# A change to a kernel

A Trainium2 kernel in raw Bass. Each change is traced through the code before it is run; then its result is given, and at the end why.

## The inputs

From the reference program:

~~~python
kernel_name = 'mk_seq_postln_d1_jaxref_r8_ddb7d6'
~~~

The reference program's inputs, by name, type and shape:

~~~text
L0_attn_x: float32 [2, 1024, 128]
L0_attn_norm_m_w: float32 [128]
L0_attn_in_proj_w: float32 [512, 128]
L0_attn_conv_w: float32 [256, 1, 4]
L0_attn_conv_b: float32 [256]
L0_attn_x_proj_w: float32 [33, 256]
L0_attn_dt_w: float32 [256, 1]
L0_attn_dt_b: float32 [256]
L0_attn_A_log: float32 [256, 16]
L0_attn_D_skip: float32 [256]
L0_attn_out_proj_w: float32 [128, 256]
L0_attn_norm_attn_w: float32 [128]
L0_attn_q_w: float32 [128, 128]
L0_attn_k_w: float32 [64, 128]
L0_attn_v_w: float32 [64, 128]
L0_attn_o_w: float32 [128, 128]
L0_attn_norm_ffn_w: float32 [128]
L0_attn_gate_w: float32 [341, 128]
L0_attn_up_w: float32 [341, 128]
L0_attn_down_w: float32 [128, 341]
L0_ffn_w1: float32 [128, 512]
L0_ffn_b1: float32 [512]
L0_ffn_w2: float32 [512, 128]
L0_ffn_b2: float32 [128]
~~~

## The kernel

This version passes the check below. Parts that the changes do not touch are left out, as marked.

~~~python
import concourse.bass as bass
from concourse import mybir
from contextlib import ExitStack
BATCH, SEQ, D = 2, 1024, 128
DI, NSTATE, DCONV = 256, 16, 4
HEADS, KV, HD = 4, 2, 32
FFN, MLP = 341, 512
CT = 512
NC = SEQ // CT
NH = DI // 128
NS, DS = 4, 32
NG, DG = NSTATE // NS, DI // DS
QT = SEQ // 128
FM = [128, 128, FFN - 256]
MM = MLP // 128
EPS_RMS, EPS_LN = 1e-6, 1e-5
W_COLS = {"in": 512, "xp": 2 * 33, "nm": 1, "na": 1, "nf": 1, "cb": 2, "dtw": 2, "dtb": 2, "dsk": 2,
          "b1": 4, "alog": 32, "out": 256, "q": 128, "k": 64, "v": 64, "o": 128, "gate": FFN,
          "up": FFN, "down": 384, "w1": 512, "w2": 512}
C_COLS = {"ident": 128, "center": 128, "mean": 128, "selD": 128, "selB": 128, "selC": 128, "sum": 32,
          "mask": 128, "ones": 128}
def offsets(cols):
    at, out = 0, {}
    for name, n in cols.items():
        out[name] = (at, n)
        at += n
    return out, at
W_AT, W_ALL = offsets(W_COLS)
C_AT, C_ALL = offsets(C_COLS)
W_FIRST = W_AT["out"][0]
SIGNALS = {
# ... lines 32 to 35 left out
    "brep_ready": 8, "crep_ready": 8, "b_stored": 8, "c_stored": 8,
    "drep_ready": 8, "durep_ready": 8, "decay_ready": 64, "drive_ready": 64, "state_ready": 64,
    "hc_ready": 64, "hc_summed": 64, "yskip_ready": 4, "y_ready": 4,
    "outproj_ready": 2, "h1_ready": 2, "xn2_ready": 2, "qk_ready": 2, "v_ready": 2, "qk_stored": 2, "v_stored": 2,
    "scores_ready": 32, "max_ready": 32, "probs_ready": 32, "rden_ready": 32, "probsn_ready": 32,
    "pt_ready": 36, "pt_even_stored": 18, "pt_odd_stored": 18, "pv_ready": 36, "attn_stored": 8,
    "oproj_ready": 2, "h2_ready": 2, "xn3_ready": 2,
    "gateup_ready": 6, "gtanh_ready": 6, "gsilu_ready": 6, "swiglu_ready": 6,
    "down_ready": 2, "h3_ready": 2, "sum_ready": 2, "centered_ready": 2, "ln1_ready": 2,
# ... lines 45 to 47 left out
def build(nc, x, wts, cst, convw, b2, out):
    fp32, bf16 = mybir.dt.float32, mybir.dt.bfloat16
    ALU, ACT, AX = mybir.AluOpType, mybir.ActivationFunctionType, mybir.AxisListType
    LN_EXP = "natural_log_exp_and_others"
    ctx = ExitStack()
    with ctx:
        def sb(name, shape, dt=fp32):
            return ctx.enter_context(nc.sbuf_tensor(name, shape, dt))
        def sem(name):
            return ctx.enter_context(nc.semaphore(name))
        w_sb = sb("w_sb", [128, W_ALL])
        c_sb = sb("c_sb", [128, C_ALL])
        def W(name, a=0, b=None):
            at, n = W_AT[name]
            return w_sb[:, at + a:at + (n if b is None else b)]
        def C(name):
            at, n = C_AT[name]
            return c_sb[:, at:at + n]
# ... lines 66 to 81 left out
        identb = sb("identb", [128, 128], bf16)
        maskb = sb("maskb", [128, 128], bf16)
# ... lines 84 to 86 left out
        log_sb = sb("log_sb", [128, NC, CT])
        rstd_sb = sb("rstd_sb", [128, NC, CT])
# ... lines 89 to 93 left out
        e_sb = sb("e_sb", [128, NC, NH, CT])
        l_sb = sb("l_sb", [128, NC, NH, CT])
        delta_sb = sb("delta_sb", [128, NC, NH, CT])
        du_sb = sb("du_sb", [128, NC, NH, CT])
        brep_sb = sb("brep_sb", [128, NC, NG, CT])
        crep_sb = sb("crep_sb", [128, NC, NG, CT])
        NDEC, NDRV, NST, NHC = 6, 4, 12, 4
        decay_sb = sb("decay_sb", [128, NDEC, CT])
        drive_sb = sb("drive_sb", [128, NDRV, CT])
        state_sb = sb("state_sb", [128, NST, CT])
        hc_sb = sb("hc_sb", [128, NHC, CT])
        y_sb = dt_sb
        convw_sb = decay_sb[:, 0:2, :].rearrange("p a t -> p (a t)").rearrange("p (j d) -> p j d", j=DCONV)
        v_sb, th_sb = drive_sb, state_sb[:, 0:4, :]
        u_sb, r_sb = hc_sb[:, 0:2, :], hc_sb[:, 2:4, :]
        pt_sb = decay_sb[:, 0:2, :]
        out_sb = decay_sb[:, 2:4, :].rearrange("p a t -> p (a t)").rearrange("p (t d) -> p t d", t=QT)
        h1_sb = zs_sb[:, 0, :, :].rearrange("p a t -> p (a t)")
        xn2_sb = e_sb[:, 0, :, :].rearrange("p a t -> p (a t)")
        q_sb = e_sb[:, 1, :, :].rearrange("p a t -> p (a t)")
        k_sb = l_sb[:, 0, :, :].rearrange("p a t -> p (a t)")
        vt_sb = sb("vt_sb", [128, QT, KV * HD])
        probs_sb = [brep_sb[:, :, :, :].rearrange("p c g t -> p (c g t)"),
                    crep_sb[:, :, :, :].rearrange("p c g t -> p (c g t)")]
        negmax_sb = sb("negmax_sb", [128, QT * HEADS])
        den_sb = sb("den_sb", [128, QT * HEADS])
        rden_sb = sb("rden_sb", [128, QT * HEADS])
        attn_sb = l_sb[:, 1, :, :].rearrange("p a t -> p (a t)")
        h2_sb = du_sb[:, 0, :, :].rearrange("p a t -> p (a t)")
        swi_sb = brep_sb[:, :, 0:3, :]
        s_sb = delta_sb[:, 0, :, :]
# ... lines 125 to 131 left out
        ps = ctx.enter_context(nc.psum_tensor("ps", [128, 8 * CT], fp32))
        def bank(k, a=0, b=CT, rows=slice(0, 128)):
            return ps[rows, k * CT + a:k * CT + b]
        DU_BANK = [2, 6]
        BC_BANK = [6, 4]
        MEANSQ = [4, 5, 6, 7, 6, 7, 6, 7]
        loaded = sem("loaded")
        rest_loaded = sem("rest_loaded")
        consts_loaded = sem("consts_loaded")
# ... lines 141 to 144 left out
        S = {name: sem(name) for name in SIGNALS}
        def turns(b):
            def wait(eng, name, k):
                eng.wait_ge(S[name], b * SIGNALS[name] + k)
            return wait
        block = ctx.enter_context(nc.Block())
        N_SETUP_DVE = 3
        @block.sync
        def _(sp):
            sp.dma_start(x_sb[:, :], x[:, 0:SEQ]).then_inc(x_loaded, 16)
            sp.dma_start(c_sb[:, :], cst).then_inc(consts_loaded, 16)
            sp.dma_start(w_sb[:, 0:W_FIRST], wts[:, 0:W_FIRST]).then_inc(loaded, 16)
            sp.dma_start(convw_sb[:, :, :].rearrange("p j d -> p (j d)"),
                         convw.to_broadcast([128, DCONV * DI])).then_inc(loaded, 16)
            sp.dma_start(w_sb[:, W_FIRST:], wts[:, W_FIRST:]).then_inc(rest_loaded, 16)
            sp.dma_start(b2_sb[:, :], b2).then_inc(out_free, 16)
            for b in range(BATCH):
                if b + 1 < BATCH:
                    sp.wait_ge(S["sum_ready"], NC * (b + 1))
                    sp.dma_start(x_sb[:, :], x[:, (b + 1) * SEQ:(b + 2) * SEQ]).then_inc(x_loaded, 16)
                sp.wait_ge(S["out_ready"], b + 1)
                sp.dma_start(out[:, b * QT:(b + 1) * QT, :], out_sb[:, :, :]).then_inc(out_free, 16)
            sp.wait_ge(out_free, 16 + 16 * BATCH)
        @block.gpsimd
        def _(pool):
# ... lines 170 to 194 left out
            nc.gpsimd.tensor_copy(identb[:, :], C("ident"))
# ... lines 196 to 212 left out
        def _(act):
            act.wait_ge(setup_pool, 1)
            def squares(src, k):
                nc.scalar.activation(sq_sb[:, k % 2, :], src, ACT.Square).then_inc(S["square_ready"], 1)
            def rstd(wait, k, eps):
                wait(act, "meansq_ready", k + 1)
                nc.scalar.activation(log_sb[:, k % 2, :], bank(MEANSQ[k]), ACT.Ln,
                                     bias=eps_sb[:, eps:eps + 1]).then_inc(S["log_ready"], 1)
                wait(act, "log_ready", k + 1)
                nc.scalar.activation(rstd_sb[:, k % 2, :], log_sb[:, k % 2, :], ACT.Exp,
                                     scale=-0.5).then_inc(S["rstd_ready"], 1)
            with act.Fori(0, BATCH) as b:
# ... lines 225 to 250 left out
                for c in range(NC):
                    wait(act, "xproj_ready", c + 1)
                    nc.scalar.activation(bc_sb[:, c, :], bank(BC_BANK[c]), ACT.Copy).then_inc(S["bc_ready"], 1)
                    wait(act, "dtpre_ready", 2 * c + 2)
                    nc.scalar.activation(l_sb[:, c, :, :], dt_sb[:, c, :, :], ACT.Abs).then_inc(S["abs_ready"], 1)
                    wait(act, "abs_ready", c + 1)
                    nc.scalar.activation(e_sb[:, c, :, :], l_sb[:, c, :, :], ACT.Exp,
                                         scale=-1.0).then_inc(S["expabs_ready"], 1)
                    wait(act, "expabs_ready", c + 1)
                    nc.scalar.activation(l_sb[:, c, :, :], e_sb[:, c, :, :], ACT.Ln,
                                         bias=C("ones")[:, 0:1]).then_inc(S["log1p_ready"], 1)
                for k in range(NC * NG):
                    wait(act, "brep_ready", k + 1)
                    nc.scalar.activation(brep_sb[:, k // NG, k % NG, :], bank(2 * (k % 2)),
                                         ACT.Copy).then_inc(S["b_stored"], 1)
                act.wait_ge(out_free, 16 * b + 16)
                wait(act, "nega_ready", 1)
                for i in range(64):
# ... lines 269 to 274 left out
                    nc.scalar.activation(decay_sb[:, i % NDEC, :], bank(s), ACT.Exp,
                                         scale=nega_sb[:, col:col + 1]).then_inc(S["decay_ready"], 1)
                for c in range(NC):
                    wait(act, "h1_ready", c + 1)
                    squares(h1_sb[:, c * CT:(c + 1) * CT], 2 + c)
                    rstd(wait, 2 + c, 0)
                for c in range(NC):
                    wait(act, "qk_ready", c + 1)
                    nc.scalar.activation(q_sb[:, c * CT:(c + 1) * CT], bank(2 * c), ACT.Copy)
                    nc.scalar.activation(k_sb[:, c * CT:(c + 1) * CT], bank(2 * c + 1),
                                         ACT.Copy).then_inc(S["qk_stored"], 1)
                def transposed(t):
                    wait(act, "pt_ready", t + 1)
                    if t >= 2:
                        wait(act, "pv_ready", t - 1)
                    nc.scalar.activation(pt_sb[:, t % 2, :], bank(4 + t % 2),
                                         ACT.Copy).then_inc(S["pt_even_stored"], 1)
                for i in range(QT + 1):
                    for pair in range(2):
                        for h in (2 * pair, 2 * pair + 1) if i < QT else ():
                            n = i * HEADS + h
                            K = (i + 1) * 128
                            wait(act, "max_ready", n + 1)
                            nc.scalar.activation(probs_sb[i % 2][:, h * SEQ:h * SEQ + K],
                                                 ps[:, (h % 2) * 2 * CT:(h % 2) * 2 * CT + K], ACT.Exp,
                                                 bias=negmax_sb[:, n:n + 1],
                                                 accum_out=den_sb[:, n:n + 1]).then_inc(S["probs_ready"], 1)
                        for t in tiles_of(i - 1, pair):
                            if t % 2 == 0:
                                transposed(t)
                    if i >= 1:
                        wait(act, "pv_ready", first_tile(i))
                        nc.scalar.activation(attn_sb[:, (i - 1) * 128:i * 128],
                                             bank(6 + (i - 1) % 2, 0, 128),
                                             ACT.Copy).then_inc(S["attn_stored"], 1)
                for c in range(NC):
                    wait(act, "h2_ready", c + 1)
                    squares(h2_sb[:, c * CT:(c + 1) * CT], 4 + c)
                    rstd(wait, 4 + c, 0)
                act.preload_act_table_set("exp_and_others")
                for u in range(6):
# ... lines 316 to 319 left out
                    nc.scalar.activation(th_sb[rows, u % 4, :], bank(2 * (u % 2), rows=rows), ACT.Tanh,
                                         scale=0.5).then_inc(S["gtanh_ready"], 1)
                act.preload_act_table_set(LN_EXP)
                for c in range(NC):
# ... lines 324 to 327 left out
                for u in range(8):
                    m = u % MM
                    wait(act, "mlp_ready", u + 1)
                    nc.scalar.activation(gelu_sb[:, u // MM, m, :], bank(u % 4), ACT.Gelu,
                                         bias=W("b1", m, m + 1)).then_inc(S["gelu_ready"], 1)
                act.preload_act_table_set(LN_EXP)
                wait(act, "meanvar_ready", 8)
                nc.scalar.activation(lv_sb[:, :], mv_sb[:, :, 1], ACT.Ln,
                                     bias=eps_sb[:, 1:2]).then_inc(S["logvar_ready"], 1)
                wait(act, "logvar_ready", 1)
                nc.scalar.activation(rs2_sb[:, :], lv_sb[:, :], ACT.Exp,
                                     scale=-0.5).then_inc(S["rstd2_ready"], 1)
        @block.vector
        def _(dve):
            dve.wait_ge(loaded, 32)
            nc.vector.tensor_scalar(win_sb[:, :], W("in"), W("nm"), None, ALU.mult).then_inc(setup_dve, 1)
            nc.vector.tensor_scalar(cbh_sb[:, :], W("cb"), 0.5, None, ALU.mult).then_inc(setup_dve, 1)
            dve.wait_ge(setup_dve, 2)
            for j in range(DCONV):
                last = nc.vector.tensor_tensor(wconv_sb[:, j, :], win_sb[:, 0:DI], convw_sb[:, j, :], ALU.mult)
            last.then_inc(setup_dve, 1)
            assert N_SETUP_DVE == 3
            def c_spread(wait, k):
                wait(dve, "crep_ready", k + 1)
                nc.vector.tensor_copy(crep_sb[:, k // NG, k % NG, :], bank(2 * (k % 2) + 1)).then_inc(S["c_stored"], 1)
            with dve.Fori(0, BATCH) as b:
                wait = turns(b)
# ... lines 355 to 368 left out
                wait(dve, "a_ready", 1)
                nc.vector.tensor_scalar(nega_sb[:, :], a_sb[:, :], -1.0, None, ALU.mult).then_inc(S["nega_ready"], 1)
                for c in range(NC):
                    wait(dve, "xproj_ready", c + 1)
# ... lines 373 to 396 left out
                def drive(i):
                    _, c, ng, s = scan_tile(i)
                    if ng == 0:
                        wait(dve, "durep_ready", i // 8 + 1)
                    if i == 0:
                        wait(dve, "b_stored", NG * NC)
                    if i >= NDRV:
                        wait(dve, "state_ready", i - NDRV + 1)
                    nc.vector.tensor_tensor(drive_sb[:, i % NDRV, :], bank(DU_BANK[i // 8 % 2] + s), brep_sb[:, c, ng, :],
                                            ALU.mult).then_inc(S["drive_ready"], 1)
                def finish_y(k):
                    h, c = k // NC, k % NC
                    wait(dve, "hc_summed", 32 * h + 8 * c + 24)
                    nc.vector.scalar_tensor_tensor(out=y_sb[:, c, h, :], in0=xs_sb[:, c, h, :],
                                                   scalar=dskh_sb[:, h:h + 1], in1=bank(4 + c), op0=ALU.mult,
                                                   op1=ALU.add).then_inc(S["yskip_ready"], 1)
                    wait(dve, "yskip_ready", k + 1)
                    nc.vector.tensor_tensor(y_sb[:, c, h, :], y_sb[:, c, h, :], zs_sb[:, c, h, :],
                                            ALU.mult).then_inc(S["y_ready"], 1)
# ... lines 416 to 435 left out
                for c in range(NC):
                    wait(dve, "outproj_ready", c + 1)
                    nc.vector.tensor_tensor(h1_sb[:, c * CT:(c + 1) * CT], x_sb[:, c * CT:(c + 1) * CT], bank(c),
                                            ALU.add).then_inc(S["h1_ready"], 1)
                for c in range(NC):
                    wait(dve, "rstd_ready", 2 + c + 1)
                    nc.vector.tensor_tensor(xn2_sb[:, c * CT:(c + 1) * CT], h1_sb[:, c * CT:(c + 1) * CT],
                                            rstd_sb[:, c, :], ALU.mult).then_inc(S["xn2_ready"], 1)
                for c in range(NC):
                    wait(dve, "v_ready", c + 1)
                    nc.vector.tensor_copy(vt_sb[:, 4 * c:4 * c + 4, :].rearrange("p a n -> p (a n)"),
                                          bank(4 + c, 0, 256)).then_inc(S["v_stored"], 1)
                def transposed(t):
                    wait(dve, "pt_ready", t + 1)
                    if t >= 2:
                        wait(dve, "pv_ready", t - 1)
                    nc.vector.tensor_copy(pt_sb[:, t % 2, :], bank(4 + t % 2)).then_inc(S["pt_odd_stored"], 1)
                def normalize(i, h):
                    n, K = i * HEADS + h, (i + 1) * 128
                    p = probs_sb[i % 2][:, h * SEQ:h * SEQ + K]
                    wait(dve, "rden_ready", n + 1)
                    nc.vector.tensor_scalar(p, p, rden_sb[:, n:n + 1], None, ALU.mult).then_inc(S["probsn_ready"], 1)
                def reciprocals(i, pair):
                    for h in (2 * pair, 2 * pair + 1):
                        n = i * HEADS + h
                        wait(dve, "probs_ready", n + 1)
                        nc.vector.reciprocal(rden_sb[:, n:n + 1], den_sb[:, n:n + 1]).then_inc(S["rden_ready"], 1)
                    for h in (2 * pair, 2 * pair + 1):
                        normalize(i, h)
                for i in range(QT + 1):
                    for pair in range(2):
                        for h in (2 * pair, 2 * pair + 1) if i < QT else ():
                            n = i * HEADS + h
                            K = (i + 1) * 128
                            wait(dve, "scores_ready", n + 1)
                            nc.vector.tensor_reduce(negmax_sb[:, n:n + 1],
                                                    ps[:, (h % 2) * 2 * CT:(h % 2) * 2 * CT + K], AX.X, ALU.max,
                                                    negate=True).then_inc(S["max_ready"], 1)
                        if pair == 0 and i >= 1:
                            reciprocals(i - 1, 1)
                        if pair == 1 and i < QT:
                            reciprocals(i, 0)
                        for t in tiles_of(i - 1, pair):
                            if t % 2:
                                transposed(t)
                for c in range(NC):
                    wait(dve, "oproj_ready", c + 1)
                    nc.vector.tensor_tensor(h2_sb[:, c * CT:(c + 1) * CT], h1_sb[:, c * CT:(c + 1) * CT], bank(c),
                                            ALU.add).then_inc(S["h2_ready"], 1)
                for c in range(NC):
                    wait(dve, "rstd_ready", 4 + c + 1)
                    nc.vector.tensor_tensor(xn2_sb[:, c * CT:(c + 1) * CT], h2_sb[:, c * CT:(c + 1) * CT],
                                            rstd_sb[:, c, :], ALU.mult).then_inc(S["xn3_ready"], 1)
                for u in range(6):
                    c, m = u // 3, u % 3
# ... lines 491 to 496 left out
                    nc.vector.tensor_tensor(swi_sb[rows, c, m, :], v_sb[rows, u % 4, :],
                                            bank(2 * (u % 2) + 1, rows=rows), ALU.mult).then_inc(S["swiglu_ready"], 1)
                for c in range(NC):
                    wait(dve, "down_ready", c + 1)
# ... lines 501 to 526 left out
        def _(pe):
            mm = nc.tensor.matmul
            def meansq(wait, k):
                wait(pe, "square_ready", k + 1)
                mm(bank(MEANSQ[k]), C("mean"), sq_sb[:, k % 2, :], start=True,
                   stop=True).then_inc(S["meansq_ready"], 1)
            pe.wait_ge(consts_loaded, 16)
            pe.wait_ge(out_free, 16)
            with pe.Fori(0, BATCH) as b:
# ... lines 536 to 552 left out
                def x_proj(c):
                    wait(pe, "gated_ready", 4 * c + 2)
                    for h in range(NH):
                        mm(bank(BC_BANK[c]), wbc_sb[:, h, :, :].rearrange("p a n -> p (a n)"), xs_sb[:, c, h, :],
                           start=(h == 0), stop=(h == NH - 1))
                    for h in range(NH):
                        last = mm(bank(BC_BANK[c] + 1), wdt_sb[:, h, :], xs_sb[:, c, h, :], start=(h == 0),
                                  stop=(h == NH - 1))
                    last.then_inc(S["xproj_ready"], 1)
# ... lines 562 to 582 left out
                def spread(q, k, src, ready):
                    pr, c, _, _ = scan_tile(8 * q)
                    for s in range(2):
                        h, j = (2 * pr + s) // 4, (2 * pr + s) % 4
                        rows = slice(32 * j, 32 * j + 32)
                        last = mm(bank(k + s), C("selD")[rows, :], src[rows, c, h, :], start=True, stop=True)
                    last.then_inc(S[ready], 1)
# ... lines 590 to 613 left out
                for c in range(NC):
                    wait(pe, "y_ready", NC + c + 1)
                    for h in range(NH):
                        last = mm(bank(c), wout_sb[:, h, :], y_sb[:, c, h, :], start=(h == 0), stop=(h == NH - 1))
                    last.then_inc(S["outproj_ready"], 1)
                for c in range(NC):
                    meansq(wait, 2 + c)
                for c in range(NC):
                    wait(pe, "xn2_ready", c + 1)
                    xn2 = xn2_sb[:, c * CT:(c + 1) * CT]
                    wait(pe, "h1_ready", 2)
                    mm(bank(2 * c), wq_sb[:, :], xn2, start=True, stop=True)
                    mm(bank(2 * c + 1), wk_sb[:, :, :].rearrange("p a n -> p (a n)"), xn2, start=True,
                       stop=True).then_inc(S["qk_ready"], 1)
                    for t in range(4):
                        last = mm(bank(4 + c, 64 * t, 64 * t + 64), xn2[:, t * 128:(t + 1) * 128], wv_sb[:, :],
                                  start=True, stop=True)
                    last.then_inc(S["v_ready"], 1)
                def scores(i, pair):
                    n = i * HEADS + 2 * pair
                    K = (i + 1) * 128
                    if n == 0:
                        wait(pe, "qk_stored", NC)
                    else:
                        wait(pe, "probs_ready", n)
                    for k0 in range(0, K, CT):
                        k1 = min(k0 + CT, K)
                        for s in range(2):
                            rows = slice(32 * (2 * pair + s), 32 * (2 * pair + s) + 32)
                            mm(bank(2 * s + k0 // CT, 0, k1 - k0), q_sb[rows, i * 128:(i + 1) * 128],
                               k_sb[rows, k0:k1], start=True, stop=(k1 < K))
                    for s in range(2):
                        mm(bank(2 * s + k0 // CT, k1 - k0 - 128, k1 - k0), identb[:, :], maskb[:, :],
                           start=False, stop=True).then_inc(S["scores_ready"], 1)
                STORED = ("pt_even_stored", "pt_odd_stored")
                def transpose(t):
                    i, j = tile_at(t)
                    wait(pe, "probsn_ready", (i + 1) * HEADS)
                    if t >= 2:
                        wait(pe, STORED[t % 2], t // 2)
                    elif t == 0:
                        wait(pe, "v_stored", 1)
                    else:
                        wait(pe, "v_stored", 2)
                    for h in range(HEADS):
                        last = nc.tensor.transpose(bank(4 + t % 2, h * 128, (h + 1) * 128),
                                                   probs_sb[i % 2][:, h * SEQ + j * 128:h * SEQ + (j + 1) * 128],
                                                   C("ident"))
                    last.then_inc(S["pt_ready"], 1)
                def weighted(t):
                    i, j = tile_at(t)
                    wait(pe, STORED[t % 2], t // 2 + 1)
                    if j == 0 and i >= 2:
                        wait(pe, "attn_stored", i - 1)
                    for h in range(HEADS):
                        kv = h // (HEADS // KV)
                        last = mm(bank(6 + i % 2, 0, 128, rows=slice(32 * h, 32 * h + 32)),
                                  vt_sb[:, j, kv * HD:(kv + 1) * HD], pt_sb[:, t % 2, h * 128:(h + 1) * 128],
                                  start=(j == 0), stop=(j == i))
                    last.then_inc(S["pv_ready"], 1)
                for i in range(QT + 1):
                    for pair in range(2):
                        if i < QT:
                            scores(i, pair)
                        for t in tiles_of(i - 1, pair):
                            transpose(t)
                            if t > first_tile(i - 1):
                                weighted(t - 1)
                    if i >= 1:
                        weighted(first_tile(i) - 1)
                for c in range(NC):
                    wait(pe, "attn_stored", 4 * c + 4)
                    wait(pe, "probs_ready", 32)
                    mm(bank(c), W("o"), attn_sb[:, c * CT:(c + 1) * CT], start=True,
                       stop=True).then_inc(S["oproj_ready"], 1)
                for c in range(NC):
                    meansq(wait, 4 + c)
                for u in range(6):
# ... lines 692 to 699 left out
                    mm(bank(2 * (u % 2) + 1, rows=rows), wup_sb[:, m * 128:m * 128 + FM[m]], xn3, start=True,
                       stop=True).then_inc(S["gateup_ready"], 1)
                for c in range(NC):
                    for m in range(3):
                        wait(pe, "swiglu_ready", 3 * c + m + 1)
                        last = mm(bank(6 + c), wdown_sb[0:FM[m], m, :], swi_sb[0:FM[m], c, m, :], start=(m == 0),
                                  stop=(m == 2))
                    last.then_inc(S["down_ready"], 1)
                for c in range(NC):
                    wait(pe, "sum_ready", c + 1)
                    mm(bank(4 + c), C("center"), s_sb[:, c, :], start=True,
                       stop=True).then_inc(S["centered_ready"], 1)
                for c in range(NC):
                    meansq(wait, 6 + c)
                for u in range(8):
# ... lines 715 to 718 left out
                    mm(bank(u % 4), W("w1", m * 128, (m + 1) * 128), ln1_sb[:, c, :], start=True,
                       stop=True).then_inc(S["mlp_ready"], 1)
                for c in range(NC):
                    wait(pe, "gelu_ready", MM * (c + 1))
                    for t in range(4):
# ... lines 724 to 726 left out
                        for m in range(MM):
                            last = mm(o, gelu_sb[:, c, m, t * 128:(t + 1) * 128], W("w2", m * 128, (m + 1) * 128),
                                      start=False, stop=(m == MM - 1))
                    last.then_inc(S["mlpout_ready"], 1)
def scan_tile(i):
    return i // 16, (i // 8) % 2, (i // 2) % 4, i % 2
def first_tile(i):
    return i * (i + 1) // 2
def tile_at(t):
    i = 0
    while first_tile(i + 1) <= t:
        i += 1
    return i, t - first_tile(i)
def tiles_of(i, half):
    if i < 0:
        return range(0)
    n = i + 1
    a, b = n * half // 2, n * (half + 1) // 2
    return range(first_tile(i) + a, first_tile(i) + b)
def kernel(**inputs):
    import numpy as np
    import concourse.bacc as bacc
    from concourse.bass_utils import run_bass_kernel_spmd
    f = {k.replace("L0_", ""): np.asarray(v) for k, v in inputs.items()}
    def halves(a, n):
        return a.reshape(n, 128, -1).transpose(1, 0, 2).reshape(128, -1)
    down = np.zeros((384, D), np.float32)
    down[:FFN] = f["attn_down_w"].T
    alog = f["attn_A_log"].reshape(DG, DS, NG, NS).transpose(3, 1, 0, 2).reshape(128, DG * NG)
    parts = {
        "in": f["attn_in_proj_w"].T, "xp": halves(f["attn_x_proj_w"].T, 2), "out": halves(f["attn_out_proj_w"].T, 2),
        "q": f["attn_q_w"].T, "k": f["attn_k_w"].T, "v": f["attn_v_w"].T, "o": f["attn_o_w"].T,
        "gate": f["attn_gate_w"].T, "up": f["attn_up_w"].T, "down": halves(down, 3),
        "w1": f["ffn_w1"], "w2": halves(f["ffn_w2"], 4),
        "nm": f["attn_norm_m_w"][:, None], "na": f["attn_norm_attn_w"][:, None], "nf": f["attn_norm_ffn_w"][:, None],
        "cb": f["attn_conv_b"].reshape(2, 128).T, "dtw": f["attn_dt_w"].reshape(2, 128).T,
        "dtb": f["attn_dt_b"].reshape(2, 128).T, "dsk": f["attn_D_skip"].reshape(2, 128).T,
        "b1": f["ffn_b1"].reshape(4, 128).T, "alog": alog,
    }
    wts = np.ascontiguousarray(np.concatenate([parts[k] for k in W_COLS], axis=1))
    p, q = np.arange(128)[:, None], np.arange(128)[None, :]
    eye = (p == q).astype(np.float32)
    consts = {
        "ident": eye, "center": eye - np.float32(1 / 128), "mean": np.full((128, 128), 1 / 128, np.float32),
        "selD": (p % 32 == q % 32).astype(np.float32),
        "selB": (p % 32 == 4 * (p // 32) + q // 32) * np.float32(0.5),
        "selC": (p % 32 == 16 + 4 * (p // 32) + q // 32).astype(np.float32),
        "sum": (p % 32 == np.arange(32)[None, :]).astype(np.float32),
        "mask": np.where(q > p, np.float32(-1e30), np.float32(0)),
        "ones": np.ones((128, 128), np.float32),
    }
    cst = np.ascontiguousarray(np.concatenate([consts[k] for k in C_COLS], axis=1).astype(np.float32))
    arrays = {
        "x": np.ascontiguousarray(f["attn_x"].reshape(BATCH * SEQ, D).T), "wts": wts, "cst": cst,
        "convw": np.ascontiguousarray(f["attn_conv_w"][:, 0, :].T.reshape(1, -1)), "b2": f["ffn_b2"].reshape(1, D),
    }
    nc = bacc.Bacc("TRN2", target_bir_lowering=False, num_devices=1)
    args = [nc.dram_tensor(n, a.shape, mybir.dt.float32, kind="ExternalInput").ap() for n, a in arrays.items()]
    out = nc.dram_tensor("out", (128, BATCH * QT, D), mybir.dt.float32, kind="ExternalOutput").ap()
    build(nc, *args, out)
    r = run_bass_kernel_spmd(nc, [arrays], core_ids=[0])
    return np.ascontiguousarray(r.results[0]["out"].transpose(1, 0, 2)).reshape(BATCH, SEQ, D)
~~~

## The check

Each version is built for the chip and then run in the instruction-level simulator with its race detector on. The run must end, and the outputs must be finite and agree with the reference within bounds. A version can fail by a data race, a semaphore race, a deadlock, NaN or inf, wrong values, a read of memory that it has not written, or a refusal by the build. The simulator fills memory that was never written with NaN and refuses most reads of bytes that still belong to an earlier tile.

## Change 1, to the kernel above

~~~diff
--- before.py
+++ after.py
@@ -36,9 +36,11 @@
     "brep_ready": 8, "crep_ready": 8, "b_stored": 8, "c_stored": 8,
     "drep_ready": 8, "durep_ready": 8, "decay_ready": 64, "drive_ready": 64, "state_ready": 64,
     "hc_ready": 64, "hc_summed": 64, "yskip_ready": 4, "y_ready": 4,
-    "outproj_ready": 2, "h1_ready": 2, "xn2_ready": 2, "qk_ready": 2, "v_ready": 2, "qk_stored": 2, "v_stored": 2,
-    "scores_ready": 32, "max_ready": 32, "probs_ready": 32, "rden_ready": 32, "probsn_ready": 32,
-    "pt_ready": 36, "pt_even_stored": 18, "pt_odd_stored": 18, "pv_ready": 36, "attn_stored": 8,
+    "outproj_ready": 2, "h1_ready": 2, "xn2_ready": 2, "qk_ready": 2, "v_ready": 2, "v_stored": 2,
+    "part1_ready": 2, "rest1_ready": 2, "part2_ready": 2, "part3_ready": 2, "stacked0": 576, "stacked1": 576,
+    "scores_ready": 32, "max_ready": 32, "maxpart_ready": 10, "maxrow_ready": 2, "maxrow_a_stored": 2,
+    "maxrow_b_stored": 2, "scorest_ready": 48, "probs_ready": 48, "pv_ready": 12, "logden_ready": 2,
+    "rden_ready": 2, "attn_stored": 2,
     "oproj_ready": 2, "h2_ready": 2, "xn3_ready": 2,
     "gateup_ready": 6, "gtanh_ready": 6, "gsilu_ready": 6, "swiglu_ready": 6,
     "down_ready": 2, "h3_ready": 2, "sum_ready": 2, "centered_ready": 2, "ln1_ready": 2,
@@ -106,19 +108,24 @@
         convw_sb = decay_sb[:, 0:2, :].rearrange("p a t -> p (a t)").rearrange("p (j d) -> p j d", j=DCONV)
         v_sb, th_sb = drive_sb, state_sb[:, 0:4, :]
         u_sb, r_sb = hc_sb[:, 0:2, :], hc_sb[:, 2:4, :]
-        pt_sb = decay_sb[:, 0:2, :]
         out_sb = decay_sb[:, 2:4, :].rearrange("p a t -> p (a t)").rearrange("p (t d) -> p t d", t=QT)
         h1_sb = zs_sb[:, 0, :, :].rearrange("p a t -> p (a t)")
         xn2_sb = e_sb[:, 0, :, :].rearrange("p a t -> p (a t)")
-        q_sb = e_sb[:, 1, :, :].rearrange("p a t -> p (a t)")
-        k_sb = l_sb[:, 0, :, :].rearrange("p a t -> p (a t)")
+        attn_sb = l_sb[:, 1, :, :].rearrange("p a t -> p (a t)")
         vt_sb = sb("vt_sb", [128, QT, KV * HD])
-        probs_sb = [brep_sb[:, :, :, :].rearrange("p c g t -> p (c g t)"),
-                    crep_sb[:, :, :, :].rearrange("p c g t -> p (c g t)")]
+        crep_b = crep_sb[:, :, :, :].rearrange("p c g t -> p (c g t)").bitcast(bf16)
+        part_sb = [crep_b[:, 2 * SEQ * n:2 * SEQ * (n + 1)].rearrange("p (w t) -> p w t", w=2) for n in range(3)]
+        rest_sb = drive_sb[:, :, :].rearrange("p (c w) t -> p c w t", c=NC)
+        state_b = state_sb[:, :, :].rearrange("p a t -> p (a t)").bitcast(bf16)
+        qstack = [state_b[:, HEADS * SEQ * n:HEADS * SEQ * (n + 1)].rearrange("p (h t) -> p h t", h=HEADS)
+                  for n in range(2)]
+        kstack = [sb("kstack_a", [128, KV, SEQ], bf16), sb("kstack_b", [128, KV, SEQ], bf16)]
+        Q_PARTS, K_PARTS = [(0, 0, 1), (0, 2, 1)], [(0, 1, 0), (2, 0, 1)]
+        pt_sb = brep_sb[:, :, :, :]
         negmax_sb = sb("negmax_sb", [128, QT * HEADS])
-        den_sb = sb("den_sb", [128, QT * HEADS])
-        rden_sb = sb("rden_sb", [128, QT * HEADS])
-        attn_sb = l_sb[:, 1, :, :].rearrange("p a t -> p (a t)")
+        maxrest_sb = sb("maxrest_sb", [128, 2, 16])
+        maxpart_sb = sb("maxpart_sb", [128, NC, 16, 3], bf16)
+        rden_sb = rstd_sb
         h2_sb = du_sb[:, 0, :, :].rearrange("p a t -> p (a t)")
         swi_sb = brep_sb[:, :, 0:3, :]
         s_sb = delta_sb[:, 0, :, :]
@@ -134,6 +141,8 @@
             return ps[rows, k * CT + a:k * CT + b]
         DU_BANK = [2, 6]
         BC_BANK = [6, 4]
+        def banks(k, n, rows=slice(0, 128)):
+            return ps[rows, k * CT:(k + n) * CT].rearrange("p (w t) -> p w t", w=n)
         MEANSQ = [4, 5, 6, 7, 6, 7, 6, 7]
         loaded = sem("loaded")
         rest_loaded = sem("rest_loaded")
@@ -159,6 +168,19 @@
             sp.dma_start(w_sb[:, W_FIRST:], wts[:, W_FIRST:]).then_inc(rest_loaded, 16)
             sp.dma_start(b2_sb[:, :], b2).then_inc(out_free, 16)
             for b in range(BATCH):
+                for c in range(NC):
+                    at = slice(c * CT, (c + 1) * CT)
+                    for n, ready in enumerate(("part1_ready", "part2_ready", "part3_ready")):
+                        sp.wait_ge(S[ready], NC * b + c + 1)
+                        for m in range(2):
+                            for g in range(3):
+                                rows = slice(32 * g, 32 * g + 32)
+                                for h in range(HEADS if Q_PARTS[m][g] == n else 0):
+                                    sp.dma_start(qstack[m][rows, h, at], part_sb[n][32 * h:32 * h + 32, 0, at]
+                                                 ).then_inc(S[f"stacked{c}"], 16)
+                                for kv in range(KV if K_PARTS[m][g] == n else 0):
+                                    sp.dma_start(kstack[m][rows, kv, at], part_sb[n][64 * kv:64 * kv + 32, 1, at]
+                                                 ).then_inc(S[f"stacked{c}"], 16)
                 if b + 1 < BATCH:
                     sp.wait_ge(S["sum_ready"], NC * (b + 1))
                     sp.dma_start(x_sb[:, :], x[:, (b + 1) * SEQ:(b + 2) * SEQ]).then_inc(x_loaded, 16)
@@ -279,34 +301,40 @@
                     squares(h1_sb[:, c * CT:(c + 1) * CT], 2 + c)
                     rstd(wait, 2 + c, 0)
                 for c in range(NC):
+                    at = slice(c * CT, (c + 1) * CT)
                     wait(act, "qk_ready", c + 1)
-                    nc.scalar.activation(q_sb[:, c * CT:(c + 1) * CT], bank(2 * c), ACT.Copy)
-                    nc.scalar.activation(k_sb[:, c * CT:(c + 1) * CT], bank(2 * c + 1),
-                                         ACT.Copy).then_inc(S["qk_stored"], 1)
-                def transposed(t):
-                    wait(act, "pt_ready", t + 1)
-                    if t >= 2:
-                        wait(act, "pv_ready", t - 1)
-                    nc.scalar.activation(pt_sb[:, t % 2, :], bank(4 + t % 2),
-                                         ACT.Copy).then_inc(S["pt_even_stored"], 1)
-                for i in range(QT + 1):
-                    for pair in range(2):
-                        for h in (2 * pair, 2 * pair + 1) if i < QT else ():
-                            n = i * HEADS + h
-                            K = (i + 1) * 128
-                            wait(act, "max_ready", n + 1)
-                            nc.scalar.activation(probs_sb[i % 2][:, h * SEQ:h * SEQ + K],
-                                                 ps[:, (h % 2) * 2 * CT:(h % 2) * 2 * CT + K], ACT.Exp,
-                                                 bias=negmax_sb[:, n:n + 1],
-                                                 accum_out=den_sb[:, n:n + 1]).then_inc(S["probs_ready"], 1)
-                        for t in tiles_of(i - 1, pair):
-                            if t % 2 == 0:
-                                transposed(t)
-                    if i >= 1:
-                        wait(act, "pv_ready", first_tile(i))
-                        nc.scalar.activation(attn_sb[:, (i - 1) * 128:i * 128],
-                                             bank(6 + (i - 1) % 2, 0, 128),
-                                             ACT.Copy).then_inc(S["attn_stored"], 1)
+                    nc.scalar.activation(part_sb[0][:, :, at], banks(2 * c, 2),
+                                         ACT.Copy).then_inc(S["part1_ready"], 1)
+                for c in range(NC):
+                    at = slice(c * CT, (c + 1) * CT)
+                    wait(act, "rest1_ready", c + 1)
+                    nc.scalar.activation(part_sb[1][:, :, at], rest_sb[:, c, :, :],
+                                         ACT.Copy).then_inc(S["part2_ready"], 1)
+                def max_rows(c):
+                    wait(act, "maxrow_ready", c + 1)
+                    nc.scalar.activation(qstack[0][96:99, 0:2, c * CT:(c + 1) * CT],
+                                         banks(0, 2, rows=slice(96, 99)), ACT.Copy).then_inc(S["maxrow_a_stored"], 1)
+                def exponential(v):
+                    c, j, h, q0 = st_unit(v)
+                    wait(act, "scorest_ready", v + 1)
+                    if v >= 8:
+                        wait(act, "pv_ready", v // 4 - 1)
+                    nc.scalar.activation(pt_sb[:, v // 4 % 2, h, q0:CT], bank(4 + v % 2, q0, CT),
+                                         ACT.Exp).then_inc(S["probs_ready"], 1)
+                def inverse_sum(c):
+                    wait(act, "pv_ready", 4 if c == 0 else 12)
+                    nc.scalar.activation(log_sb[:, c, :], bank(7), ACT.Ln).then_inc(S["logden_ready"], 1)
+                    wait(act, "logden_ready", c + 1)
+                    nc.scalar.activation(rden_sb[:, c, :], log_sb[:, c, :], ACT.Exp,
+                                         scale=-1.0).then_inc(S["rden_ready"], 1)
+                max_rows(0)
+                for v in range(16):
+                    exponential(v)
+                max_rows(1)
+                inverse_sum(0)
+                for v in range(16, 48):
+                    exponential(v)
+                inverse_sum(1)
                 for c in range(NC):
                     wait(act, "h2_ready", c + 1)
                     squares(h2_sb[:, c * CT:(c + 1) * CT], 4 + c)
@@ -339,6 +367,7 @@
                                      scale=-0.5).then_inc(S["rstd2_ready"], 1)
         @block.vector
         def _(dve):
+            nc.vector.memset(kstack[0][96:99, :, :], 1.0)
             dve.wait_ge(loaded, 32)
             nc.vector.tensor_scalar(win_sb[:, :], W("in"), W("nm"), None, ALU.mult).then_inc(setup_dve, 1)
             nc.vector.tensor_scalar(cbh_sb[:, :], W("cb"), 0.5, None, ALU.mult).then_inc(setup_dve, 1)
@@ -445,39 +474,46 @@
                     wait(dve, "v_ready", c + 1)
                     nc.vector.tensor_copy(vt_sb[:, 4 * c:4 * c + 4, :].rearrange("p a n -> p (a n)"),
                                           bank(4 + c, 0, 256)).then_inc(S["v_stored"], 1)
-                def transposed(t):
-                    wait(dve, "pt_ready", t + 1)
-                    if t >= 2:
-                        wait(dve, "pv_ready", t - 1)
-                    nc.vector.tensor_copy(pt_sb[:, t % 2, :], bank(4 + t % 2)).then_inc(S["pt_odd_stored"], 1)
-                def normalize(i, h):
-                    n, K = i * HEADS + h, (i + 1) * 128
-                    p = probs_sb[i % 2][:, h * SEQ:h * SEQ + K]
-                    wait(dve, "rden_ready", n + 1)
-                    nc.vector.tensor_scalar(p, p, rden_sb[:, n:n + 1], None, ALU.mult).then_inc(S["probsn_ready"], 1)
-                def reciprocals(i, pair):
-                    for h in (2 * pair, 2 * pair + 1):
-                        n = i * HEADS + h
-                        wait(dve, "probs_ready", n + 1)
-                        nc.vector.reciprocal(rden_sb[:, n:n + 1], den_sb[:, n:n + 1]).then_inc(S["rden_ready"], 1)
-                    for h in (2 * pair, 2 * pair + 1):
-                        normalize(i, h)
-                for i in range(QT + 1):
-                    for pair in range(2):
-                        for h in (2 * pair, 2 * pair + 1) if i < QT else ():
-                            n = i * HEADS + h
-                            K = (i + 1) * 128
-                            wait(dve, "scores_ready", n + 1)
-                            nc.vector.tensor_reduce(negmax_sb[:, n:n + 1],
-                                                    ps[:, (h % 2) * 2 * CT:(h % 2) * 2 * CT + K], AX.X, ALU.max,
-                                                    negate=True).then_inc(S["max_ready"], 1)
-                        if pair == 0 and i >= 1:
-                            reciprocals(i - 1, 1)
-                        if pair == 1 and i < QT:
-                            reciprocals(i, 0)
-                        for t in tiles_of(i - 1, pair):
-                            if t % 2:
-                                transposed(t)
+                for c in range(NC):
+                    at = slice(c * CT, (c + 1) * CT)
+                    wait(dve, "part1_ready", c + 1)
+                    nc.vector.tensor_tensor(rest_sb[:, c, :, :], banks(2 * c, 2), part_sb[0][:, :, at],
+                                            ALU.subtract).then_inc(S["rest1_ready"], 1)
+                for c in range(NC):
+                    at = slice(c * CT, (c + 1) * CT)
+                    wait(dve, "part2_ready", c + 1)
+                    nc.vector.tensor_tensor(part_sb[2][:, :, at], rest_sb[:, c, :, :], part_sb[1][:, :, at],
+                                            ALU.subtract).then_inc(S["part3_ready"], 1)
+                def max_parts(c):
+                    m = negmax_sb[:, 16 * c:16 * c + 16]
+                    wait(dve, "max_ready", 16 * c + 16)
+                    nc.vector.tensor_copy(maxpart_sb[:, c, :, 0], m).then_inc(S["maxpart_ready"], 1)
+                    wait(dve, "maxpart_ready", 5 * c + 1)
+                    nc.vector.tensor_tensor(maxrest_sb[:, 0, :], m, maxpart_sb[:, c, :, 0],
+                                            ALU.subtract).then_inc(S["maxpart_ready"], 1)
+                    wait(dve, "maxpart_ready", 5 * c + 2)
+                    nc.vector.tensor_copy(maxpart_sb[:, c, :, 1], maxrest_sb[:, 0, :]).then_inc(S["maxpart_ready"], 1)
+                    wait(dve, "maxpart_ready", 5 * c + 3)
+                    nc.vector.tensor_tensor(maxrest_sb[:, 1, :], maxrest_sb[:, 0, :], maxpart_sb[:, c, :, 1],
+                                            ALU.subtract).then_inc(S["maxpart_ready"], 1)
+                    wait(dve, "maxpart_ready", 5 * c + 4)
+                    nc.vector.tensor_copy(maxpart_sb[:, c, :, 2], maxrest_sb[:, 1, :]).then_inc(S["maxpart_ready"], 1)
+                    wait(dve, "maxrow_ready", c + 1)
+                    nc.vector.tensor_copy(qstack[0][96:99, 2:4, c * CT:(c + 1) * CT],
+                                          banks(2, 2, rows=slice(96, 99))).then_inc(S["maxrow_b_stored"], 1)
+                def weighted_values(c):
+                    wait(dve, "rden_ready", c + 1)
+                    nc.vector.tensor_tensor(attn_sb[:, c * CT:(c + 1) * CT], rden_sb[:, c, :], bank(6),
+                                            ALU.mult).then_inc(S["attn_stored"], 1)
+                for n in range(QT * HEADS):
+                    K = (n // HEADS + 1) * 128
+                    wait(dve, "scores_ready", n + 1)
+                    nc.vector.tensor_reduce(negmax_sb[:, n:n + 1], ps[:, n % 2 * 2 * CT:n % 2 * 2 * CT + K], AX.X,
+                                            ALU.max, negate=True).then_inc(S["max_ready"], 1)
+                    if n % 16 == 15:
+                        max_parts(n // 16)
+                weighted_values(0)
+                weighted_values(1)
                 for c in range(NC):
                     wait(dve, "oproj_ready", c + 1)
                     nc.vector.tensor_tensor(h2_sb[:, c * CT:(c + 1) * CT], h1_sb[:, c * CT:(c + 1) * CT], bank(c),
@@ -629,61 +665,74 @@
                         last = mm(bank(4 + c, 64 * t, 64 * t + 64), xn2[:, t * 128:(t + 1) * 128], wv_sb[:, :],
                                   start=True, stop=True)
                     last.then_inc(S["v_ready"], 1)
-                def scores(i, pair):
-                    n = i * HEADS + 2 * pair
+                def scores(n):
+                    i, h = n // HEADS, n % HEADS
                     K = (i + 1) * 128
-                    if n == 0:
-                        wait(pe, "qk_stored", NC)
-                    else:
-                        wait(pe, "probs_ready", n)
+                    if n % 16 == 0:
+                        wait(pe, f"stacked{n // 16}", 576)
+                    if n >= 2:
+                        wait(pe, "max_ready", n - 1)
                     for k0 in range(0, K, CT):
                         k1 = min(k0 + CT, K)
-                        for s in range(2):
-                            rows = slice(32 * (2 * pair + s), 32 * (2 * pair + s) + 32)
-                            mm(bank(2 * s + k0 // CT, 0, k1 - k0), q_sb[rows, i * 128:(i + 1) * 128],
-                               k_sb[rows, k0:k1], start=True, stop=(k1 < K))
-                    for s in range(2):
-                        mm(bank(2 * s + k0 // CT, k1 - k0 - 128, k1 - k0), identb[:, :], maskb[:, :],
-                           start=False, stop=True).then_inc(S["scores_ready"], 1)
-                STORED = ("pt_even_stored", "pt_odd_stored")
-                def transpose(t):
-                    i, j = tile_at(t)
-                    wait(pe, "probsn_ready", (i + 1) * HEADS)
-                    if t >= 2:
-                        wait(pe, STORED[t % 2], t // 2)
-                    elif t == 0:
-                        wait(pe, "v_stored", 1)
-                    else:
-                        wait(pe, "v_stored", 2)
+                        for m in range(2):
+                            mm(bank(2 * (n % 2) + k0 // CT, 0, k1 - k0), qstack[m][0:96, h, i * 128:(i + 1) * 128],
+                               kstack[m][0:96, h // 2, k0:k1], start=(m == 0), stop=(m == 1 and k1 < K))
+                    mm(bank(2 * (n % 2) + k0 // CT, k1 - k0 - 128, k1 - k0), identb[:, :], maskb[:, :],
+                       start=False, stop=True).then_inc(S["scores_ready"], 1)
+                def max_rows(c):
+                    wait(pe, "maxpart_ready", 5 * c + 5)
                     for h in range(HEADS):
-                        last = nc.tensor.transpose(bank(4 + t % 2, h * 128, (h + 1) * 128),
-                                                   probs_sb[i % 2][:, h * SEQ + j * 128:h * SEQ + (j + 1) * 128],
-                                                   C("ident"))
-                    last.then_inc(S["pt_ready"], 1)
-                def weighted(t):
-                    i, j = tile_at(t)
-                    wait(pe, STORED[t % 2], t // 2 + 1)
-                    if j == 0 and i >= 2:
-                        wait(pe, "attn_stored", i - 1)
-                    for h in range(HEADS):
-                        kv = h // (HEADS // KV)
-                        last = mm(bank(6 + i % 2, 0, 128, rows=slice(32 * h, 32 * h + 32)),
-                                  vt_sb[:, j, kv * HD:(kv + 1) * HD], pt_sb[:, t % 2, h * 128:(h + 1) * 128],
-                                  start=(j == 0), stop=(j == i))
+                        for i in range(4):
+                            last = mm(bank(h, i * 128, (i + 1) * 128, rows=slice(96, 99)),
+                                      maxpart_sb[:, c, i * HEADS + h, :], identb[:, :], start=True, stop=True)
+                    last.then_inc(S["maxrow_ready"], 1)
+                def scores_t(v):
+                    c, j, h, q0 = st_unit(v)
+                    if v in (0, 16):
+                        wait(pe, "maxrow_a_stored", c + 1)
+                        wait(pe, "maxrow_b_stored", c + 1)
+                        wait(pe, "v_stored", NC)
+                    if v >= 2:
+                        wait(pe, "probs_ready", v - 1)
+                    o = bank(4 + v % 2, q0, CT)
+                    at = slice(c * CT + q0, (c + 1) * CT)
+                    mm(o, kstack[0][0:99, h // 2, j * 128:(j + 1) * 128], qstack[0][0:99, h, at], start=True,
+                       stop=False)
+                    last = mm(o, kstack[1][0:96, h // 2, j * 128:(j + 1) * 128], qstack[1][0:96, h, at], start=False,
+                              stop=(j < 4 * c))
+                    if j >= 4 * c:
+                        last = mm(bank(4 + v % 2, q0, q0 + 128), maskb[:, :], identb[:, :], start=False, stop=True)
+                    last.then_inc(S["scorest_ready"], 1)
+                def weighted(g):
+                    c, j, _, q0 = st_unit(4 * g)
+                    wait(pe, "probs_ready", 4 * g + 4)
+                    if g == 4:
+                        wait(pe, "attn_stored", 1)
+                    for k in (6, 7):
+                        for h in range(HEADS):
+                            kv = h // (HEADS // KV)
+                            last = mm(bank(k, q0, CT, rows=slice(32 * h, 32 * h + 32)),
+                                      vt_sb[:, j, kv * HD:(kv + 1) * HD] if k == 6 else C("ones")[:, 0:32],
+                                      pt_sb[:, g % 2, h, q0:CT], start=(j == 0), stop=(j == 4 * c + 3))
                     last.then_inc(S["pv_ready"], 1)
-                for i in range(QT + 1):
-                    for pair in range(2):
-                        if i < QT:
-                            scores(i, pair)
-                        for t in tiles_of(i - 1, pair):
-                            transpose(t)
-                            if t > first_tile(i - 1):
-                                weighted(t - 1)
-                    if i >= 1:
-                        weighted(first_tile(i) - 1)
-                for c in range(NC):
-                    wait(pe, "attn_stored", 4 * c + 4)
-                    wait(pe, "probs_ready", 32)
+                for n in range(16):
+                    scores(n)
+                max_rows(0)
+                for v in range(16):
+                    scores(16 + v)
+                    scores_t(v)
+                    if v % 4 == 3 and v > 3:
+                        weighted(v // 4 - 1)
+                max_rows(1)
+                weighted(3)
+                for g in range(4, 12):
+                    for v in range(4 * g, 4 * g + 4):
+                        scores_t(v)
+                    if g > 4:
+                        weighted(g - 1)
+                weighted(11)
+                for c in range(NC):
+                    wait(pe, "attn_stored", c + 1)
                     mm(bank(c), W("o"), attn_sb[:, c * CT:(c + 1) * CT], start=True,
                        stop=True).then_inc(S["oproj_ready"], 1)
                 for c in range(NC):
@@ -730,19 +779,9 @@
                     last.then_inc(S["mlpout_ready"], 1)
 def scan_tile(i):
     return i // 16, (i // 8) % 2, (i // 2) % 4, i % 2
-def first_tile(i):
-    return i * (i + 1) // 2
-def tile_at(t):
-    i = 0
-    while first_tile(i + 1) <= t:
-        i += 1
-    return i, t - first_tile(i)
-def tiles_of(i, half):
-    if i < 0:
-        return range(0)
-    n = i + 1
-    a, b = n * half // 2, n * (half + 1) // 2
-    return range(first_tile(i) + a, first_tile(i) + b)
+def st_unit(v):
+    c, g = (0, v // 4) if v < 16 else (1, v // 4 - 4)
+    return c, g, v % 4, max(0, (g - 4 * c) * 128)
 def kernel(**inputs):
     import numpy as np
     import concourse.bacc as bacc
~~~

### Trace

1. The diff, hunk by hunk.
- Buffers: `part_sb` over `crep_sb` as bf16, `rest_sb` over `drive_sb`, `qstack` over `state_sb`, new `kstack`, `maxrest_sb`, `maxpart_sb`; `pt_sb` over `brep_sb`, `rden_sb` over `rstd_sb`.
- `banks(k, n)`: a view of several PSUM banks.
- SP: DMAs that stack the q and k parts.
- ACT: part copies, `max_rows`, `exponential`, `inverse_sum`.
- DVE: a memset of `kstack[0][96:99]`, rests, reductions, `max_parts`, `weighted_values`.
- PE: `scores`, `max_rows`, `scores_t`, `weighted`, and a new loop order over banks 0-7.
- Helpers: `st_unit` replaces the tile helpers.

2. Sizes of the views. `crep_sb` holds 2*4*512 = 4096 fp32, which is 8192 bf16; three parts of 2048 need 6144. `state_sb` holds 12*512 fp32, or 12288 bf16; two stacks of 4096 need 8192. `rest_sb` uses all four drive slots as 2 by 2. All fit. `kstack` adds 8 KiB per partition; the total cannot be formed because allocations are left out.

3. Does the `stacked` count match its wait? Per c, `Q_PARTS` has six entries with four heads, 24 DMAs, and `K_PARTS` six entries with two kv heads, 12 DMAs. 36*16 = 576, and PE waits for `b*576 + 576`. The Trainium skill's DMA page warns that a partial count on a shared semaphore does not say which transfer landed; here the wait takes the complete total. The next batch's increments follow `part1_ready` of that batch, after PE has passed this wait. Closed.

4. Terms of the product. Stack 0 pairs q parts (0,0,1) with k parts (0,1,0); stack 1 pairs (0,2,1) with (2,0,1). That gives the six leading products. K rows `64*kv` are those of head 2*kv, and `h // 2` selects the kv head. The values agree with the old scores.

5. Does `scores(1)` overwrite bank 2 while `part1` or `rest1` of c = 1 still reads it? `scores(0)` waits `stacked0` at 576, which needs `part3_ready` 1. On DVE both `rest1` instructions precede the first `part3` in a strict FIFO, and `rest1` of c = 1 waits `part1_ready` 2. Both readers of bank 2 are therefore done. Closed by `wait(pe, f"stacked{n // 16}", 576)`.

6. The reduction loop. `scores(n)` uses banks 0,1 for even n and 2,3 for odd n. For n = 2 the wait is `max_ready` 1, so the reduction of n = 0 is complete before bank 0 is rewritten. For n = 15 it is `max_ready` 14, covering n = 13 on the same banks. That pairing covers reductions only.

7. `max_rows(0)` on PE waits `maxpart_ready` 5, the last of five DVE steps after `max_ready` 16. It writes banks 0-3, partitions 96-98, 128 columns at a time, each with `start=True, stop=True`. All earlier reductions are over. It signals `maxrow_ready` 1.

8. Readers of those rows. ACT: `wait(act, "maxrow_ready", c + 1)`, then a Copy from `banks(0, 2, rows=slice(96, 99))`, signalling `maxrow_a_stored`. DVE: the same wait, then a copy from `banks(2, 2, ...)`, signalling `maxrow_b_stored`. PE must see both before banks 0-3 are written again.

9. What does PE issue next? The loop is `for v in range(16): scores(16 + v); scores_t(v)`, so `scores(16)` comes first. Its waits are `stacked1` at 576 and `max_ready` 15.
- `stacked1` depends on `part1/2/3` of c = 1 alone, which on ACT and DVE precede the max rows.
- `max_ready` had reached 16 before `max_rows(0)` could start.
Neither is behind `maxrow_a_stored`. With K = 640, `scores(16)` writes all 128 partitions of bank 0 (k0 = 0) and columns 0-127 of bank 1 (k0 = 512). These include partitions 96-98, which ACT reads.

10. Could some other line order it? `wait(pe, "maxrow_a_stored", c + 1)` stands inside `scores_t(0)`, issued after `scores(16)`. ACT's wait on `maxrow_ready` lets its read begin as soon as the PE matmul ends, and `scores(16)` is the next PE work. The skill's PSUM page says two engines on one bank and quadrant at once raise a collision, and that readers mostly get wrong data. Nothing orders the ACT read before the PE write.

11. Banks 2,3 for DVE: `scores(17)` waits `max_ready` 16, also already met. However, `scores_t(0)` stands between `scores(16)` and `scores(17)` and waits for both stored signals, so DVE's read of banks 2,3 is ordered. The uncovered pair is ACT's read of banks 0,1 alone.

12. The second `max_rows(1)`. After it come `weighted(3)` on banks 6,7 and `scores_t(16)` with both waits. Banks 0 and 1 are next written by the `W("o")` products, behind `attn_stored`, and banks 2 and 3 only after those. Ordered.

13. Deadlock. `scores_t(15)` needs `probs_ready` 14; `exponential(12)` needs `pv_ready` 2, from `weighted(1)` at v = 11. `inverse_sum(0)` needs `pv_ready` 4, from `weighted(3)`, which needs `probs_ready` 16, already issued on ACT before. `weighted(4)` needs `attn_stored` 1, and DVE reaches `weighted_values(0)` after `max_parts(1)`. No cycle.

14. Unwritten memory. `kstack[0][96:99]` is set by the memset at DVE's start, and DMAs touch rows 0-95 only. `qstack[0][96:99]` is written by ACT for heads 0,1 and DVE for heads 2,3 before `scores_t`. No gap.

15. Operand legality. PE and the copies start at partition 96 with three rows; matmul outputs are at most 512 columns; each DVE subtraction takes at most one PSUM input. Nothing printed is plainly refused. SBUF space stays open because of the left-out allocations.

16. Weighing. The one fault found is certain on every schedule as a missing order: in the first batch `scores(16)` may rewrite banks 0 and 1 while ACT's `max_rows(0)` copy reads partitions 96-98. The forecast is a race report on PSUM between PE's write and ACT's read, with a refusal for space a smaller possibility.

Verdict before the run: it fails with a data race (chance of passing: 5 in 100).

### Result

The version failed with a data race.

~~~text
PsumBankConflict: PSUM bank conflict (core 0): PE WRITE(ps) and the earlier Activation READ(ps) both use PSUM bank 0, partitions 96-127, and nothing orders them: the earlier instruction is Activation instruction #110 and engine PE is only synchronized with Activation instructions through #109.
Prior Instruction I-979 : ACT Activation wait:S[maxrow_ready]>=R[Activation_tmp_656] out=[dt.bfloat16@state_sb_set+1179648:[[12288, 3], [1024, 2], [1, 512]]] in=[dt.float32@ps_set+393216:[[4096, 3], [1, 1024]], 0, 1, 0] func=ActivationFunctionType.Copy  update:S[maxrow_a_stored]++1
Current Instruction I-2878 :  PE Matmult wait:S[max_ready]>=R[PE_tmp_2875] out=[dt.float32@ps_set:[[4096, 128], [1, 512]]] in=[dt.bfloat16@kstack_a_set:[[2048, 96], [1, 512]], dt.bfloat16@state_sb_set+512:[[12288, 96], [1, 128]]] start_tensor_calc=True stop_tensor_calc=False tile_size=(128, 128) tile_position=(0, 0) 
~~~

## Trying a fix

Steps 9 and 10 found this fault. Activation I-979, `max_rows(0)` updating `maxrow_a_stored`, reads banks 0 and 1 on partitions 96-98. PE I-2878, in `scores(16)`, writes bank 0 behind `max_ready` only; PE is synchronized through Activation #109, one short of the reader #110.

~~~diff
--- before.py
+++ after.py
@@ -671,4 +671,6 @@
                     if n % 16 == 0:
                         wait(pe, f"stacked{n // 16}", 576)
+                    if n == 16:
+                        wait(pe, "maxrow_a_stored", 1)
                     if n >= 2:
                         wait(pe, "max_ready", n - 1)
~~~

`scores(16)` now starts after ACT has read banks 0 and 1. ACT needs only `maxrow_ready` 1, which PE signals before this wait, so no cycle arises. Banks 2 and 3 stay covered by the waits in `scores_t(0)`, and the second round already waits in `scores_t(16)`. No count or space changes. The remaining risk is a second fault hidden behind the first, in left-out lines or in the numeric bounds. Chance of passing: 88 in 100.

The patched version passed the check.

The run confirms that the race is gone and that nothing hidden behind it fails the check; the patched version was not run on a chip. The cause says "behind `max_ready` only", but `scores(16)` also waits for `stacked1`, which does not follow ACT's copy either. The patch cures the fault and gives up only the unsafe overlap of `scores(16)` with that copy. The same wait directly after PE's `max_rows(0)` call would serve too.

## Why change 1 failed

The rule, in the message and on the Trainium skill's PSUM page, is that two engines must not use one bank and quadrant at once. That page has the chip raise a collision and readers mostly get wrong data, so on a chip the copied rows could be wrong (not run). Before the change, `wait(pe, "probs_ready", n)` held each later score write behind ACT's exponential, the last reader of those banks.

The trace in hindsight. The forecast was right. Steps 9, 10 and 11 decided it and hold: they found the write that no wait puts after ACT's row copy, and limited the gap to banks 0 and 1. The patched version, which differs only in one wait, settles the space and legality doubts of step 15 for the check. Only the SBUF total, which steps 2 and 15 left open, rested on left-out allocations.

To carry over. When a change adds a new reader on another engine to PSUM banks that are written again, check that the first later write into each of those banks is ordered after the read. A wait for the reader's own signal, or for one that can only come after it, does this, but only if it is issued before that write and not in a helper issued after it.
